# A change to a kernel

A Trainium2 kernel in Tile for eight cores. Each change is traced through the code before it is run; then its result is given, and at the end why.

## The inputs

From the reference program:

~~~python
kernel_name = 'mk_seq_postln_d1_jaxref_r4_91a93c'
~~~

The reference program's inputs, by name, type and shape, before any split over the cores:

~~~text
L0_attn_x: bfloat16 [16, 512, 256]
L0_attn_Wq: bfloat16 [256, 256]
L0_attn_Wk: bfloat16 [256, 256]
L0_attn_Wv: bfloat16 [256, 256]
L0_attn_gq: bfloat16 [16]
L0_attn_gk: bfloat16 [16]
L0_attn_Wo: bfloat16 [256, 256]
L0_attn_bo: bfloat16 [256]
L0_attn_ln_w: bfloat16 [256]
L0_attn_ln_b: bfloat16 [256]
L0_ffn_ln_gamma: bfloat16 [256]
L0_ffn_ln_beta: bfloat16 [256]
L0_ffn_mu: bfloat16 [256, 16, 16]
L0_ffn_scale: bfloat16 [1]
L0_ffn_w1: bfloat16 [16, 256, 64]
L0_ffn_b1: bfloat16 [16, 64]
L0_ffn_w2: bfloat16 [16, 64, 256]
L0_ffn_b2: bfloat16 [16, 256]
~~~

## The kernel

This version passes the check below. Parts that the changes do not touch are left out, as marked.

~~~python
import contextlib
import numpy as np
import ml_dtypes
from concourse import mybir, bass
from concourse.libnrt import get_dma_mask_from_physical, PhysicalAddress, logical_to_physical_core_id
A = mybir.ActivationFunctionType
O = mybir.AluOpType
X = mybir.AxisListType.X
BF = mybir.dt.bfloat16
F32 = mybir.dt.float32
THRESH = 0.29514
SHARP = 15.0
EPS = 1e-5
# ... lines 14 to 36 left out
class Counted:
    def __init__(self, eng):
        self.eng, self.cols = eng, 0
    def matmul(self, out, lhsT, rhs, **kw):
        self.cols += int(np.prod(rhs.shape[1:]))
        return self.eng.matmul(out, lhsT=lhsT, rhs=rhs, **kw)
    def transpose(self, out, in_, ident):
        self.cols += 128
        return self.eng.transpose(out, in_, ident)
def kernel(tc, ins, outs):
    nc = tc.nc
    I = {k.replace("L0_", ""): v for k, v in ins.items()}
    out = outs[0]
    x = I["attn_x"]
    V, S, G = nc.vector, nc.scalar, nc.gpsimd
    T = Counted(nc.tensor)
    ET_ = mybir.EngineType
    with contextlib.ExitStack() as es:
# ... lines 55 to 61 stand in the diff
        turn = {k: 0 for k in banks}
        def psum(kind, shape, dt):
            t = banks[kind][turn[kind] % 2]
            turn[kind] += 1
            n = int(np.prod(shape[1:]))
            ap = t[:] if dt == F32 else t[:].bitcast(dt)
            ap = ap[0:shape[0], 0:n]
            if len(shape) == 3:
                ap = ap.rearrange("p (a b) -> p a b", a=shape[1])
            elif len(shape) == 4:
                ap = ap.rearrange("p (a b c) -> p a b c", a=shape[1], b=shape[2])
            return ap
        def misc(shape, dt=F32):
            return psum("mi", shape, dt)
        def avt(shape, dt=F32):
            return psum("av", shape, dt)
        def big(shape, dt=F32):
            return psum("sc", shape, dt)
# ... lines 80 to 82 left out
        xt = [cp.tile([128, 4, 256], BF, name=f"x{b}") for b in range(2)]
# ... lines 84 to 87 left out
        wqk = cp.tile([128, 2, 512], BF, name="wqk")
        wv = cp.tile([128, 2, 256], BF, name="wv")
        wo = cp.tile([128, 2, 256], BF, name="wo")
        cols = cp.tile([128, 4], BF, name="cols")
        g16 = cp.tile([16, 2], BF, name="g16")
        nc.sync.dma_start(out=xt[0][:, 0:2, :], in_=xr[0][:, 0:2, :])
        S.dma_start(out=ct[:], in_=ctab[:, :])
        nc.sync.dma_start(out=wqk[:, :, 0:256], in_=I["attn_Wq"].rearrange("(k p) n -> p k n", p=128))
        S.dma_start(out=wqk[:, :, 256:512], in_=I["attn_Wk"].rearrange("(k p) n -> p k n", p=128))
        S.preload_act_table_set("natural_log_exp_and_others")
        with nc.allow_non_contiguous_dma(reason="small columns"):
            G.dma_start(out=cols[:, 0:2], in_=I["attn_ln_w"].rearrange("(k p) -> p k", p=128))
            G.dma_start(out=cols[:, 2:4], in_=I["attn_ln_b"].rearrange("(k p) -> p k", p=128))
            G.dma_start(out=g16[:, 0:1], in_=I["attn_gq"].rearrange("(p o) -> p o", o=1))
            G.dma_start(out=g16[:, 1:2], in_=I["attn_gk"].rearrange("(p o) -> p o", o=1))
        nc.sync.dma_start(out=xt[0][:, 2:4, :], in_=xr[0][:, 2:4, :])
# ... lines 104 to 106 left out
        nc.sync.dma_start(out=xt[1][:], in_=xr[1])
        nc.sync.dma_start_transpose(out=xTt[1][:], in_=x[1])
        wor = I["attn_Wo"].rearrange("(g q c d) n -> c q d g n", g=2, q=2, c=4, d=16)
        for c in range(4):
            for q in range(2):
                nc.sync.dma_start(out=wo[32 * c + 16 * q:32 * c + 16 * q + 16], in_=wor[c, q])
        rows = cp.tile([128, 3, 256], BF, name="rows")
        for i, k in enumerate(("attn_bo", "ffn_ln_gamma", "ffn_ln_beta")):
            nc.sync.dma_start(out=rows[:, i, :], in_=I[k].rearrange("(o d) -> o d", o=1).to_broadcast([128, 256]))
# ... lines 116 to 133 left out
        ident = ct[:, 0:128]
# ... lines 135 to 138 left out
        V.memset(epst[:], EPS)
        ones = cp.tile([128, 128], BF, name="ones")
        V.memset(ones[:], 1.0)
        mk = cp.tile([128, 6], F32, name="mk")
        V.tensor_copy(mk[:], ct[:, 256:262])
        colf = cp.tile([128, 4], F32, name="colf")
        mhalf = cp.tile([128, 8], F32, name="mhalf")
        G.memset(mhalf[:], -0.5)
        onesf = cp.tile([128, 128], F32, name="onesf")
        G.memset(onesf[:], 1.0)
# ... lines 149 to 151 left out
        for b in range(2):
            vp = cp.tile([128, 4, 2, 256], BF, name=f"vpad{b}")
            G.memset(vp[:].bitcast(U32), 0)
            vpad.append(vp)
        for b in range(2):
            h_ = cp.tile([128, 8, 32], BF, name=f"hbd{b}")
            G.memset(h_[:].bitcast(U32), 0)
            hbd.append(h_)
# ... lines 160 to 162 left out
        xb = [cp.tile([128, 4, 256], F32, name=f"xb{b}") for b in range(2)]
# ... lines 164 to 167 left out
        for k in range(2):
            for g in range(2):
                G.tensor_copy(wvp[:, k, 128 * g:128 * g + 128].rearrange("p (c q d) -> p q c d", c=4, q=2),
# ... lines 171 to 173 left out
        def newton(dst, src, n, pool=False):
            y = dst
            t = wk.tile([128, n], F32, name=f"nt{n}")
            V.tensor_scalar(y.bitcast(I32), src.bitcast(I32), 1, None, O.arith_shift_right)
            V.tensor_scalar(y.bitcast(I32), y.bitcast(I32), -1, 0x5F3759DF, O.mult, O.add)
            for _ in range(3):
                if pool:
                    G.tensor_tensor(t[:], y, y, O.mult)
                    G.tensor_tensor(t[:], t[:], src, O.mult)
                    G.tensor_scalar(t[:], t[:], -0.5, 1.5, O.mult, O.add)
                    G.tensor_tensor(y, t[:], y, O.mult)
                else:
                    V.tensor_tensor(t[:], y, y, O.mult)
                    V.scalar_tensor_tensor(t[:], t[:], -0.5, src, O.mult, O.mult)
                    V.scalar_tensor_tensor(y, t[:], 1.5, y, O.add, O.mult)
        def h16(ap):
            return ap.rearrange("p (h d) -> p h d", d=16)
        def prologue0():
            stats = cp.tile([128, 4, 6], F32, name="stats0")
            mv = cp.tile([128, 4, 2], F32, name="mv0")
            lv = cp.tile([128, 4], F32, name="lv0")
            rs = cp.tile([128, 4], F32, name="rs0")
            xh = wk.tile([128, 4, 256], BF, name="xh0", tag="t_xh", bufs=1)
            xnT = wk.tile([128, 2, 512], BF, name="xnT0", tag="t_xnT", bufs=1)
            sq = wk.tile([128, 4, 512], F32, name="sq0", tag="t_sq", bufs=1)
            ss = cp.tile([128, 128], F32, name="ss0")
            rn = cp.tile([128, 128], F32, name="rn0")
            qkh = wk.tile([128, 4, 512], BF, name="qkh0", tag="t_qkh", bufs=1)
            pqs = []
            def lnorm(h):
                for c in (2 * h, 2 * h + 1):
                    V.bn_stats(stats[:, c, :], xt[0][:, c, :])
                    V.bn_aggr(mv[:, c, :], stats[:, c, :])
                s2 = slice(2 * h, 2 * h + 2)
                S.activation(lv[:, s2], mv[:, s2, 1], A.Ln, bias=epst[:])
                S.activation(rs[:, s2], lv[:, s2], A.Exp, scale=-0.5)
                if h == 0:
                    V.tensor_copy(colf[:], cols[:])
            def project(h):
                for c in (2 * h, 2 * h + 1):
                    V.tensor_scalar(xh[:, c, :], xt[0][:, c, :], mv[:, c, 0:1], rs[:, c:c + 1], O.subtract, O.mult)
                for k in range(2):
                    tn = misc([128, 256], BF)
                    for ci in range(2):
                        T.transpose(tn[:, ci * 128:(ci + 1) * 128], xh[:, 2 * h + ci, k * 128:(k + 1) * 128], ident)
                    dst = xnT[:, k, h * 256:(h + 1) * 256]
                    if k == 0:
                        V.tensor_scalar(dst, tn[:], colf[:, 0:1], colf[:, 2:3], O.mult, O.add)
                    else:
                        S.activation(dst, tn[:], A.Identity, scale=colf[:, 1:2], bias=colf[:, 3:4])
                for ci in range(2):
                    c = 2 * h + ci
                    pq = (avt if h == 0 else misc)([128, 512])
                    for k in range(2):
                        T.matmul(pq[:], lhsT=xnT[:, k, c * 128:(c + 1) * 128], rhs=wqk[:, k, :], start=k == 0, stop=k == 1)
                    S.activation(sq[:, c, :], pq[:], A.Square)
                    pqs.append(pq)
            def norm(h):
                for c in (2 * h, 2 * h + 1):
                    V.tensor_reduce(ss[:, c * 32:(c + 1) * 32], h16(sq[:, c, :]), X, O.add)
                sl = slice(64 * h, 64 * h + 64)
                V.tensor_scalar_max(ss[:, sl], ss[:, sl], 1e-24)
                if h == 0:
                    S.activation(rn[:, sl], ss[:, sl], A.Ln)
                    S.activation(rn[:, sl], rn[:, sl], A.Exp, scale=-0.5)
                    S.preload_act_table(A.Sigmoid)
                else:
                    newton(rn[:, sl], ss[:, sl], 64)
                for ci in range(2):
                    c = 2 * h + ci
                    V.tensor_tensor(h16(qkh[:, c, :]), h16(pqs[2 * h + ci][:]),
                                    rn[:, c * 32:(c + 1) * 32].unsqueeze(2).to_broadcast([128, 32, 16]), O.mult)
            def back(h):
# ... lines 247 to 253 stand in the diff
                    for ci in range(2):
                        T.transpose(tk[:, g, ci * 128:(ci + 1) * 128], qkh[:, 2 * h + ci, 256 + g * 128:256 + (g + 1) * 128], ident)
                yield
                for g in range(2):
                    for p in range(2):
                        dk = kT[0][p][:, g, h * 256:(h + 1) * 256]
# ... lines 260 to 273 stand in the diff
                gm = cp.tile([128, 2], F32, name=f"gm{p}")
                V.tensor_scalar(gm[:], gc[:], mk[:, p:p + 1], None, O.mult)
                V.tensor_scalar(gqm[p][:], cu[:, 640:768], gm[:, 0:1], None, O.mult)
                V.tensor_scalar(gkm[p][:], cu[:, 640:768].rearrange("p (h d) -> p h d", d=16)[:, :, 0], gm[:, 1:2], None, O.mult)
        def values(b):
            for c2 in range(2):
                pg = misc([128, 2, 2, 8])
                for c in range(2):
                    cc = c2 * 2 + c
# ... lines 283 to 295 stand in the diff
                    sg = gk[:].rearrange("p c (h q) -> p c h q", q=2)[:, :, :, q].unsqueeze(3).to_broadcast([128, 2, 8, 16])
                    V.tensor_tensor(dst, sv, sg, O.mult)
                yield
        def gates(b):
            for g in range(2):
                pg = misc([128, 512])
                for p in range(2):
# ... lines 303 to 310 stand in the diff
            mv = cp.tile([128, 4, 2], F32, name="mv1")
            ve = cp.tile([128, 4], F32, name="ve1")
            rs = cp.tile([128, 4], F32, name="rs1")
            xh = wk.tile([128, 4, 256], BF, name="xh1", tag="t_xh", bufs=1)
            xhT = cp.tile([128, 4, 2, 128], BF, name="xhT1")
            xnT = wk.tile([128, 2, 512], BF, name="xnT1", tag="t_xnT", bufs=1)
# ... lines 317 to 358 stand in the diff
            t0 = th * 256
            sc = big([128, 2, 2, 256])
            for par in range(2):
                for jj in range(2):
                    j = jp * 2 + jj
                    T.matmul(sc[:, jj, par, :], lhsT=kT[b][par][32 * j:32 * j + 32, g, s * 128:(s + 1) * 128],
                             rhs=qT[b][par][32 * j:32 * j + 32, g, t0:t0 + 256], start=True, stop=True, tile_position=(32 * j, 0))
            rt = wk.tile([128, 2, 2, 256], BF, name="rt", tag="rt", bufs=14)
            S.activation(rt[:], sc[:], A.Sigmoid, scale=SHARP)
            return rt
        def gather(b, th, g, s, jp, rt):
            key = (b, th, g)
            if key not in avs:
                avs[key] = [avt([128, 512]), 0]
            av, n = avs[key]
            av = av[:, 0:256]
            for jj in range(2):
                for par in range(2):
                    c = 2 * jj + par
                    T.matmul(av[32 * c:32 * c + 32, :], lhsT=vpad[b][:, s, jp, g * 128 + 32 * c:g * 128 + 32 * c + 32],
                             rhs=rt[:, jj, par, :], start=n == 0, stop=n == 7, tile_position=(0, 32 * c))
            avs[key][1] = n + 1
            if n == 7:
                if g == 0:
                    st[b][f"coll{th}"] = cp.tile([128, 2, 256], BF, name=f"coll{b}{th}")
                V.tensor_tensor(st[b][f"coll{th}"][:, g, :], av[:], gs[b][:, g, th * 256:th * 256 + 256], O.mult)
        def post(b, th, tail=False):
            d = st[b]
            if th == 0:
                d["x1"] = cp.tile([128, 4, 256], F32, name=f"x1{b}")
                d["xn"] = cp.tile([128, 4, 256], BF, name=f"xn{b}")
# ... lines 390 to 428 stand in the diff
            if not dma:
                tp = misc([128, 2, 256], BF)
                for k in range(2):
                    for cc in range(2):
                        T.transpose(tp[:, k, cc * 128:(cc + 1) * 128], xu[:, cc, k * 128:(k + 1) * 128], ident)
                V.tensor_copy(d["xuT"][:, :, th * 256:th * 256 + 256], tp[:])
            else:
                for cc in range(2):
                    c = th * 2 + cc
                    nc.sync.dma_start_transpose(out=d["xuT"][:, :, c * 128:(c + 1) * 128], in_=xu[:, cc, :])
        def prep_mu():
# ... lines 440 to 445 stand in the diff
                    T.matmul(pn[:, sh:sh + 1], lhsT=m2[:, k, sh * 128:(sh + 1) * 128], rhs=ones[:, 0:1], start=k == 0, stop=k == 1)
            nm = wk.tile([128, 2], F32, name="nm")
# ... lines 448 to 459 stand in the diff
            yield
        def logT(dst, b, sh, stop=True):
            for k in range(2):
                T.matmul(dst, lhsT=mus[:, k, sh * 128:(sh + 1) * 128], rhs=st[b]["xuT"][:, k, :], start=k == 0, stop=stop and k == 1)
        def ffn_a(b, tail=False):
            d = st[b]
            xuT = d["xuT"]
            nr = wk.tile([128, 4], F32, name="nr")
            d["dr"] = dr = wk.tile([128, 4, 128], BF, name="dr")
            d["ncx"] = ncx = wk.tile([128, 2], F32, name="ncx")
            if tail:
                d["LT"] = LT = big([128, 2, 512])
                for sh in range(2):
                    logT(LT[:, sh, :], b, sh)
                V.tensor_reduce(ncx[:], LT[:], X, O.max, negate=True)
            else:
                for sh in range(2):
                    LT = misc([128, 512])
                    logT(LT[:], b, sh)
                    V.tensor_reduce(ncx[:, sh:sh + 1], LT[:], X, O.max, negate=True)
                    yield
            for c2 in range(2):
                L = misc([128, 2, 256])
                for c in range(2):
                    for k in range(2):
                        T.matmul(L[:, c, :], lhsT=xuT[:, k, (c2 * 2 + c) * 128:(c2 * 2 + c + 1) * 128], rhs=mus[:, k, :], start=k == 0, stop=k == 1)
                V.tensor_reduce(nr[:, c2 * 2:c2 * 2 + 2], L[:], X, O.max, negate=True)
                for c in range(2):
                    V.tensor_scalar(dr[:, c2 * 2 + c, :], ident, nr[:, c2 * 2 + c:c2 * 2 + c + 1], None, O.mult)
                yield
        def exp_mm(b, tail=False):
            d = st[b]
            if tail:
                LT = [d["LT"][:, 0, :], d["LT"][:, 1, :]]
            else:
                LT = []
                for sh in range(2):
                    t = misc([128, 512])
                    logT(t[:], b, sh)
                    LT.append(t[:])
            L2 = big([128, 2, 512])
            for sh in range(2):
                logT(L2[:, sh, :], b, sh, stop=False)
                T.matmul(L2[:, sh, :], lhsT=ones[:], rhs=d["dr"][:].rearrange("p c n -> p (c n)"), start=False, stop=True)
            d["LTs"], d["L2"] = LT, L2
        def exps(b):
            d = st[b]
            LT, L2 = d["LTs"], d["L2"]
            d["ET"] = wk.tile([128, 2, 512], BF, name="ET", bufs=1)
            d["CT"] = wk.tile([128, 2, 512], BF, name="CT", bufs=1)
            d["den"] = wk.tile([128, 2], F32, name="den")
            S.preload_act_table(A.Exp)
            for sh in range(2):
                S.activation(d["ET"][:, sh, :], LT[sh], A.Exp, bias=d["ncx"][:, sh:sh + 1], accum_out=d["den"][:, sh:sh + 1])
            S.activation(d["CT"][:], L2[:], A.Exp)
            S.preload_act_table(A.Sigmoid)
        def ffn_b(b, tail=False):
            d = st[b]
            ET, CT, den, xn = d["ET"], d["CT"], d["den"], d["xn"]
            rd = wk.tile([128, 2], F32, name="rd")
            E = wk.tile([128, 2, 4, 128], BF, name="E", bufs=1)
            V.reciprocal(rd[:], den[:])
            for sh in range(2):
                V.tensor_scalar(ET[:, sh, :], ET[:, sh, :], rd[:, sh:sh + 1], None, O.mult)
                if tail:
                    te = misc([128, 4, 128], BF)
                    for c in range(4):
                        T.transpose(te[:, c, :], ET[:, sh, c * 128:(c + 1) * 128], ident)
                    if sh == 0:
                        V.tensor_copy(E[:, sh], te[:])
                    else:
                        S.copy(E[:, sh], te[:])
            if not tail:
                nc.sync.dma_start_transpose(out=E[:].rearrange("p a c t -> p (a c) t"), in_=ET[:].rearrange("p a n -> p (a n)"))
            yield
            sT = wk.tile([128, 2, 256], BF, name="sT")
            for k in range(2):
                pst = misc([128, 256])
                for c in range(4):
                    T.matmul(pst[:].rearrange("p (a s) -> p a s", a=2), lhsT=xn[:, c, k * 128:(k + 1) * 128], rhs=E[:, :, c, :], start=c == 0, stop=c == 3)
                if tail and k == 1:
                    S.copy(sT[:, k, :], pst[:])
                else:
                    V.tensor_copy(sT[:, k, :], pst[:])
            yield
            hp = misc([128, 8, 32])
            T.matmul(hp[:].rearrange("p a b -> p (a b)"), lhsT=b1[:], rhs=sel8, start=True, stop=False, skip_group_check=True)
            for q in range(8):
                for k in range(2):
                    T.matmul(hp[:, q, :], lhsT=w1[:, k, 2 * q:2 * q + 2, :].rearrange("p a b -> p (a b)"), rhs=sT[:, k, 32 * q:32 * q + 32], start=False, stop=k == 1, skip_group_check=True)
            d["hp"] = hp
            cs = misc([128, 4])
            for c in range(4):
                for sh in range(2):
                    T.matmul(cs[:, c:c + 1], lhsT=CT[:, sh, c * 128:(c + 1) * 128], rhs=ones[:, 0:1], start=sh == 0, stop=sh == 1)
            d["rc"] = wk.tile([128, 4], F32, name="rc")
            V.reciprocal(d["rc"][:], cs[:])
            yield
        def erf(b):
            d = st[b]
            d["er"] = wk.tile([128, 8, 32], F32, name="er")
            S.activation(d["er"][:], d["hp"][:], A.Erf, scale=float(1.0 / np.sqrt(2.0)))
        def ffn_c(b, tail=False):
            d = st[b]
            er, hp, CT, rc, x1 = d["er"], d["hp"], d["CT"], d["rc"], d["x1"]
# ... lines 565 to 570 stand in the diff
            for q in range(8):
                r = 32 * (q % 4)
                T.matmul(so[r:r + 32, q // 4, :], lhsT=hbd[b][:, q, :], rhs=w2[:, q, :], start=False, stop=True, skip_group_check=True, tile_position=(0, r))
            sos = wk.tile([128, 2, 256], BF, name="sos")
# ... lines 575 to 596 stand in the diff
                r = arm.logical % 8
                if r == 0:
                    if slot == 0:
                        cc_.wait_entry_barrier(synchronizes=[every[b][:]])
                    cc_.wait_inc(cc_.sems[slot], 80, acquire=[every[b][:, :, c0 * 256:c1 * 256]])
                    continue
                dst = PhysicalAddress.from_phys(logical_to_physical_core_id(arm.logical - r))
                m = get_dma_mask_from_physical(int(arm) % 128, dst.phys)
                cc_.remote_dma(every[b][:, r - 1, c0 * 256:c1 * 256], fin[:, c0:c1, :].rearrange("p c d -> p (c d)"),
                               remote_sem=cc_.sems[slot], pid=dst.pnc, routing_id=dst.rid, dma_engine_mask=m)
        def store(b, c0, c1):
            fin = st[b]["fin"]
            nc.sync.dma_start(out=out[b].rearrange("(c p) d -> p c d", p=128)[:, c0:c1, :], in_=fin[:, c0:c1, :])
            for r in range(1, 8):
                nc.sync.dma_start(out=out[2 * r + b].rearrange("(c p) d -> p c d", p=128)[:, c0:c1, :],
                                  in_=every[b][:, r - 1, c0 * 256:c1 * 256].rearrange("p (c d) -> p c d", d=256))
        def run(gen):
            for _ in gen:
                pass
        def nx(gen):
            next(gen, None)
# ... lines 618 to 625 stand in the diff
        project(0)
        project(1)
        order = []
        for b in range(2):
            order += [(b, 0, g, s, jp) for g in range(2) for s in range(2) for jp in range(2)]
            order += [(b, 0, g, s, jp) for g in range(2) for s in range(2, 4) for jp in range(2)]
            order += [(b, 1, g, s, jp) for g in range(2) for s in range(4) for jp in range(2)]
        rts, done = {}, [0]
        def sc_(i):
            if i < 64:
                rts[i] = scores(*order[i])
        def av_(hi):
# ... lines 638 to 728 stand in the diff
        run(fb[1])
        erf(1)
        run(fc[1])
        with tc.collective(replica_groups=[list(range(8))], shared_outs=[every[1][:]], sems=2, stream="late") as cc_:
            send(cc_, 1, 0, 0, 2)
            send(cc_, 1, 1, 2, 4)
        store(1, 0, 2)
        store(1, 2, 4)
~~~

## The check

Each version is built for the chip and then run in the instruction-level simulator with its race detector on. The run must end, and the outputs must be finite and agree with the reference within bounds. A version can fail by a data race, a semaphore race, a deadlock, NaN or inf, wrong values, a read of memory that it has not written, or a refusal by the build. The simulator fills memory that was never written with NaN and refuses most reads of bytes that still belong to an earlier tile. Tile gives a tile its slot at its first write; tiles of one tag take their slots in the order in which the code first writes them, while other ready work may be reordered; a deadlock over slots is found when the kernel is built. The race detector takes semaphore waits and drains, with what follows from them, as order. Queue order serves between TensorE's matmuls and transposes, except in the row-tile case below; on another engine it does not order a compute instruction's write after an earlier compute instruction's read, whatever the distance. It also counts as data races, when nothing orders them, two engines on one PSUM bank and 32-partition quadrant, reads included; two matmuls from different row tiles of one tiling mode into one bank and quadrant; and two Pool instructions in which different Q7 cores both read or both write the same 16 partitions, the cores being counted from each operand's start partition. A wait on an engine's compute instruction covers its earlier compute instructions. Most reads of SBUF or PSUM bytes last written under another tensor's name are refused, padding included.

## Change 1, to the kernel above

~~~diff
--- before.py
+++ after.py
@@ -55,7 +55,7 @@
         cp = es.enter_context(tc.tile_pool(name="const", bufs=1))
         wk = es.enter_context(tc.tile_pool(name="work", bufs=2))
         ps = es.enter_context(tc.tile_pool(name="psum", bufs=1, space=bass.MemoryType.PSUM))
-        es.enter_context(tc.manual_schedule(engines={ET_.Activation, ET_.PE}))
+        es.enter_context(tc.manual_schedule(engines={ET_.Activation, ET_.PE, ET_.DVE, ET_.Pool}))
         banks = {"sc": [ps.tile([128, 1024], F32, name=f"sc{i}") for i in range(2)],
                  "av": [ps.tile([128, 512], F32, name=f"av{i}") for i in range(2)],
                  "mi": [ps.tile([128, 512], F32, name=f"mi{i}") for i in range(2)]}
@@ -247,7 +247,7 @@
                 if h == 0:
                     tq, tk = big([128, 2, 256], BF), big([128, 2, 256], BF)
                 else:
-                    tq, tk = avt([128, 2, 256], BF), avt([128, 2, 256], BF)
+                    tq, tk = misc([128, 2, 256], BF), misc([128, 2, 256], BF)
                 for g in range(2):
                     for ci in range(2):
                         T.transpose(tq[:, g, ci * 128:(ci + 1) * 128], qkh[:, 2 * h + ci, g * 128:(g + 1) * 128], ident)
@@ -260,14 +260,16 @@
                         V.tensor_scalar(dk, tk[:, g, :], mk[:, p:p + 1], mk[:, 4 + p:5 + p], O.mult, O.add)
                     for p in range(2):
                         dq = qT[0][p][:, g, h * 256:(h + 1) * 256]
-                        if h == 0:
+                        if h == 0 and g == 0:
                             S.activation(dq, tq[:, g, :], A.Identity, scale=mk[:, p:p + 1], bias=mk[:, 2 + p:3 + p])
                         else:
                             V.tensor_scalar(dq, tq[:, g, :], mk[:, p:p + 1], mk[:, 2 + p:3 + p], O.mult, O.add)
+                    yield
             return lnorm, project, norm, back
         def gate_consts():
-            pg = avt([128, 2])
+            pg = misc([128, 2])
             T.matmul(pg[:], lhsT=cu[0:16, 512:640], rhs=g16[:], start=True, stop=True)
+            yield
             gc = cp.tile([128, 2], F32, name="gc")
             V.tensor_copy(gc[:], pg[:])
             for p in range(2):
@@ -283,13 +285,13 @@
                     for g in range(2):
                         for p in range(2):
                             T.matmul(pg[:, c, g, :], lhsT=kT[b][p][:, g, cc * 128:(cc + 1) * 128], rhs=gkm[p][:], start=p == 0, stop=p == 1)
-                gk = wk.tile([128, 2, 16], F32, name="gk")
-                V.tensor_copy(gk[:], pg.rearrange("p c g h -> p c (g h)"))
                 pv = misc([128, 2, 256])
                 for c in range(2):
                     cc = c2 * 2 + c
                     for k in range(2):
                         T.matmul(pv[:, c, :], lhsT=xTt[b][:, k, cc * 128:(cc + 1) * 128], rhs=wvp[:, k, :], start=k == 0, stop=k == 1)
+                gk = wk.tile([128, 2, 16], F32, name="gk")
+                V.tensor_copy(gk[:], pg.rearrange("p c g h -> p c (g h)"))
                 for q in range(2):
                     dst = vpad[b][:, c2 * 2:c2 * 2 + 2, q, :].rearrange("p c (h q d) -> p c h q d", q=2, d=16)[:, :, :, q, :]
                     sv = pv.rearrange("p c (h q d) -> p c h q d", q=2, d=16)[:, :, :, q, :]
@@ -303,8 +305,10 @@
                     T.matmul(pg[:], lhsT=gqm[p][:], rhs=qT[b][p][:, g, :], start=p == 0, stop=p == 1)
                 V.tensor_copy(gs[b][:, g, :], pg[:])
                 yield
+        def resid(b):
             for c in range(4):
                 G.tensor_tensor(xb[b][:, c, :], xt[b][:, c, :], rows[:, 0, :], O.add)
+                yield
         def prologue1():
             b = 1
             stats = cp.tile([128, 4, 6], F32, name="stats1")
@@ -317,42 +321,61 @@
             for c in range(4):
                 V.bn_stats(stats[:, c, :], xt[b][:, c, :])
                 V.bn_aggr(mv[:, c, :], stats[:, c, :])
+                if c == 1:
+                    yield
             V.tensor_scalar(ve[:], mv[:, :, 1], EPS, None, O.add)
             G.tensor_tensor(rs[:], ve[:], mhalf[:, 0:4], O.pow)
             yield
             for c in range(4):
-                G.tensor_scalar(xh[:, c, :], xt[b][:, c, :], mv[:, c, 0:1], rs[:, c:c + 1], O.subtract, O.mult)
+                V.tensor_scalar(xh[:, c, :], xt[b][:, c, :], mv[:, c, 0:1], rs[:, c:c + 1], O.subtract, O.mult)
             nc.sync.dma_start_transpose(out=xhT[:].rearrange("p c k t -> p (c k) t"), in_=xh[:].rearrange("p c d -> p (c d)"))
             yield
             for k in range(2):
-                G.tensor_scalar(xnT[:, k, :].rearrange("p (c t) -> p c t", c=4), xhT[:, :, k, :], colf[:, k:k + 1], colf[:, 2 + k:3 + k], O.mult, O.add)
+                V.tensor_scalar(xnT[:, k, :].rearrange("p (c t) -> p c t", c=4), xhT[:, :, k, :], colf[:, k:k + 1], colf[:, 2 + k:3 + k], O.mult, O.add)
+            yield
             ss = cp.tile([128, 128], F32, name="ss1")
             rn = cp.tile([128, 128], F32, name="rn1")
             qr = wk.tile([128, 4, 512], F32, name="qr1", tag="t_sq", bufs=1)
             qkh = wk.tile([128, 4, 512], BF, name="qkh1", tag="t_qkh", bufs=1)
             qkT = cp.tile([128, 4, 4, 128], BF, name="qkT1")
-            for c in range(4):
-                pq = misc([128, 512])
-                for k in range(2):
-                    T.matmul(pq[:], lhsT=xnT[:, k, c * 128:(c + 1) * 128], rhs=wqk[:, k, :], start=k == 0, stop=k == 1)
-                V.tensor_copy(qr[:, c, :], pq[:])
-                sq = wk.tile([128, 512], BF, name="sq1")
-                G.tensor_tensor(sq[:], qr[:, c, :], qr[:, c, :], O.mult)
-                V.tensor_reduce(ss[:, c * 32:(c + 1) * 32], h16(sq[:]), X, O.add)
-                yield
-            for h in range(2):
+            sqs = {}
+            def red(c):
+                V.tensor_reduce(ss[:, c * 32:(c + 1) * 32], h16(sqs[c][:]), X, O.add)
+            def norm_h(h):
                 hs = slice(64 * h, 64 * h + 64)
                 V.tensor_scalar_max(ss[:, hs], ss[:, hs], 1e-24)
-                newton(rn[:, hs], ss[:, hs], 64, True)
+                newton(rn[:, hs], ss[:, hs], 64)
+            def mul_h(h):
                 for c in (2 * h, 2 * h + 1):
                     V.tensor_tensor(h16(qkh[:, c, :]), h16(qr[:, c, :]),
                                     rn[:, c * 32:(c + 1) * 32].unsqueeze(2).to_broadcast([128, 32, 16]), O.mult)
                 cs = slice(2 * h, 2 * h + 2)
                 nc.sync.dma_start_transpose(out=qkT[:, cs].rearrange("p c k t -> p (c k) t"), in_=qkh[:, cs, :].rearrange("p c d -> p (c d)"))
+            def split_h(h):
+                cs = slice(2 * h, 2 * h + 2)
                 for p in range(2):
                     for (dst, off, cc) in ((kT, 2, 4), (qT, 0, 2)):
-                        eng = G if p == 0 else V
-                        eng.tensor_scalar(dst[b][p][:, :, 256 * h:256 * h + 256].rearrange("p g (c t) -> p c g t", c=2), qkT[:, cs, off:off + 2, :], mk[:, p:p + 1], mk[:, cc + p:cc + p + 1], O.mult, O.add)
+                        V.tensor_scalar(dst[b][p][:, :, 256 * h:256 * h + 256].rearrange("p g (c t) -> p c g t", c=2), qkT[:, cs, off:off + 2, :], mk[:, p:p + 1], mk[:, cc + p:cc + p + 1], O.mult, O.add)
+            for c in range(4):
+                pq = misc([128, 512])
+                for k in range(2):
+                    T.matmul(pq[:], lhsT=xnT[:, k, c * 128:(c + 1) * 128], rhs=wqk[:, k, :], start=k == 0, stop=k == 1)
+                if c > 0:
+                    red(c - 1)
+                V.tensor_copy(qr[:, c, :], pq[:])
+                sqs[c] = wk.tile([128, 512], BF, name="sq1")
+                G.tensor_tensor(sqs[c][:], qr[:, c, :], qr[:, c, :], O.mult)
+                yield
+            red(3)
+            norm_h(0)
+            mul_h(0)
+            yield
+            norm_h(1)
+            mul_h(1)
+            yield
+            split_h(0)
+            yield
+            split_h(1)
             yield
         avs = {}
         def scores(b, th, g, s, jp):
@@ -390,39 +413,54 @@
                 d["xuT"] = cp.tile([128, 2, 512], BF, name=f"xuT{b}")
             coll = d[f"coll{th}"]
             xu = wk.tile([128, 2, 256], BF, name="xu")
+            py = misc([128, 2, 256])
+            for cc in range(2):
+                for g in range(2):
+                    T.matmul(py[:, cc, :], lhsT=coll[:, g, cc * 128:(cc + 1) * 128], rhs=wo[:, g, :], start=g == 0, stop=g == 1)
+            yield
+            z = wk.tile([128, 2, 256], F32, name="z")
+            stt = wk.tile([128, 2, 6], F32, name="stt")
+            mv = wk.tile([128, 2, 2], F32, name="mvz")
+            vv = wk.tile([128, 2, 2], F32, name="vv")
+            rr = wk.tile([128, 2, 2], F32, name="rr")
+            for cc in range(2):
+                V.tensor_tensor(z[:, cc, :], py[:, cc, :], xb[b][:, th * 2 + cc, :], O.add)
+                V.bn_stats(stt[:, cc, :], z[:, cc, :])
+                V.bn_aggr(mv[:, cc, :], stt[:, cc, :])
+            V.tensor_scalar(vv[:, :, 0], mv[:, :, 1], EPS, None, O.add)
+            V.tensor_scalar(vv[:, :, 1], mv[:, :, 1], 1.0 + EPS, EPS * EPS, O.mult, O.add)
+            G.tensor_tensor(rr[:], vv[:], mhalf[:, 0:4].rearrange("p (a b) -> p a b", a=2), O.pow)
+            yield
+            xg = wk.tile([128, 2, 256], F32, name="xg", bufs=1)
+            sq = wk.tile([128, 2], F32, name="sqs")
+            rn = wk.tile([128, 2], F32, name="rn2")
+            for cc in range(2):
+                V.scalar_tensor_tensor(xg[:, cc, :], z[:, cc, :], mv[:, cc, 0:1], rows[:, 1, :], O.subtract, O.mult)
             for cc in range(2):
                 c = th * 2 + cc
-                py = misc([128, 256])
-                for g in range(2):
-                    T.matmul(py[:], lhsT=coll[:, g, cc * 128:(cc + 1) * 128], rhs=wo[:, g, :], start=g == 0, stop=g == 1)
-                z = wk.tile([128, 256], F32, name="z")
-                V.tensor_tensor(z[:], py[:], xb[b][:, c, :], O.add)
-                stt = wk.tile([128, 6], F32, name="stt")
-                mv = wk.tile([128, 2], F32, name="mvz")
-                V.bn_stats(stt[:], z[:])
-                V.bn_aggr(mv[:], stt[:])
-                vv = wk.tile([128, 2], F32, name="vv")
-                V.tensor_scalar(vv[:, 0:1], mv[:, 1:2], EPS, None, O.add)
-                V.tensor_scalar(vv[:, 1:2], mv[:, 1:2], 1.0 + EPS, EPS * EPS, O.mult, O.add)
-                rr = wk.tile([128, 2], F32, name="rr")
-                G.tensor_tensor(rr[:], vv[:], mhalf[:, 0:2], O.pow)
-                xg = wk.tile([128, 256], F32, name="xg")
-                V.scalar_tensor_tensor(xg[:], z[:], mv[:, 0:1], rows[:, 1, :], O.subtract, O.mult)
                 xn = d["xn"][:, c, :]
-                V.scalar_tensor_tensor(xn, xg[:], rr[:, 1:2], rows[:, 2, :], O.mult, O.add)
-                junk = wk.tile([128, 256], F32, name="junk")
-                sq = wk.tile([128, 1], F32, name="sqs")
+                V.scalar_tensor_tensor(xn, xg[:, cc, :], rr[:, cc, 1:2], rows[:, 2, :], O.mult, O.add)
+                junk = wk.tile([128, 256], BF, name="junk")
                 if tail:
-                    S.activation(junk[:], xn, A.Square, accum_out=sq[:])
+                    S.activation(junk[:], xn, A.Square, accum_out=sq[:, cc:cc + 1])
                 else:
-                    V.scalar_tensor_tensor(junk[:], xn, 1.0, xn, O.mult, O.mult, accum_out=sq[:])
-                V.tensor_scalar_max(sq[:], sq[:], 1e-24)
-                rn = wk.tile([128, 1], F32, name="rn2")
-                G.tensor_tensor(rn[:], sq[:], mhalf[:, 0:1], O.pow)
-                V.tensor_scalar(xu[:, cc, :], xn, rn[:], None, O.mult)
-                G.tensor_scalar(d["x1"][:, c, :], z[:], mv[:, 0:1], rr[:, 0:1], O.subtract, O.mult)
+                    V.scalar_tensor_tensor(junk[:], xn, 1.0, xn, O.mult, O.mult, accum_out=sq[:, cc:cc + 1])
+            V.tensor_scalar_max(sq[:], sq[:], 1e-24)
+            G.tensor_tensor(rn[:], sq[:], mhalf[:, 0:2], O.pow)
+            yield
+            for cc in range(2):
+                c = th * 2 + cc
+                V.tensor_scalar(xu[:, cc, :], d["xn"][:, c, :], rn[:, cc:cc + 1], None, O.mult)
+                if not tail:
+                    G.tensor_scalar(d["x1"][:, c, :], z[:, cc, :], mv[:, cc, 0:1], rr[:, cc, 0:1], O.subtract, O.mult)
+            d["xu"] = xu
+            if tail:
+                nb = wk.tile([128, 2], F32, name="nb")
+                V.scalar_tensor_tensor(nb[:], mv[:, :, 0], -1.0, rr[:, :, 0], O.mult, O.mult)
                 yield
-            d["xu"] = xu
+                for cc in range(2):
+                    S.activation(d["x1"][:, th * 2 + cc, :], z[:, cc, :], A.Identity, scale=rr[:, cc, 0:1], bias=nb[:, cc:cc + 1])
+            yield
         def post_t(b, th, dma=False):
             d = st[b]
             xu = d["xu"]
@@ -440,6 +478,7 @@
             V.tensor_copy(sclf[:], scl[:])
             m2 = wk.tile([128, 2, 256], BF, name="m2")
             G.tensor_tensor(m2[:], mu[:], mu[:], O.mult)
+            yield
             pn = misc([128, 2])
             for sh in range(2):
                 for k in range(2):
@@ -448,12 +487,14 @@
             V.tensor_scalar_max(nm[:], pn[:], 1e-24)
             rm = wk.tile([128, 2], F32, name="rm")
             G.tensor_tensor(rm[:], nm[:], mhalf[:, 0:2], O.pow)
+            yield
             V.tensor_scalar(rm[:], rm[:], sclf[:], None, O.mult)
-            yield
             dg = wk.tile([128, 2, 128], F32, name="dgm")
+            for sh in range(2):
+                V.tensor_scalar(dg[:, sh, :], ident, rm[:, sh:sh + 1], None, O.mult)
+            yield
             pr = misc([128, 256])
             for sh in range(2):
-                V.tensor_scalar(dg[:, sh, :], ident, rm[:, sh:sh + 1], None, O.mult)
                 T.matmul(pr[:, sh * 128:(sh + 1) * 128], lhsT=onesf[:], rhs=dg[:, sh, :], start=True, stop=True)
             for k in range(2):
                 V.tensor_tensor(mus[:, k, :], mu[:, k, :], pr[:], O.mult)
@@ -565,6 +606,7 @@
             for i in range(2):
                 V.scalar_tensor_tensor(hbd[b][64 * i:64 * i + 64, :, 16 * i:16 * i + 16], er[64 * i:64 * i + 64, :, 16 * i:16 * i + 16], 1.0,
                                        hp[64 * i:64 * i + 64, :, 16 * i:16 * i + 16], O.add, O.mult)
+            yield
             so = misc([128, 2, 256])
             for sh in range(2):
                 T.matmul(so[:, sh, :], lhsT=sel16[:, sh * 128:(sh + 1) * 128], rhs=b2[:], start=sh == 0, stop=False, skip_group_check=True)
@@ -575,22 +617,27 @@
             V.tensor_scalar(sos[:], so[:], 0.5, None, O.mult)
             yield
             d["fin"] = fin = cp.tile([128, 4, 256], BF, name=f"fin{b}")
-            for c in range(4):
-                po = avt([128, 256]) if tail and c % 2 else misc([128, 256])
-                for sh in range(2):
-                    T.matmul(po[:], lhsT=CT[:, sh, c * 128:(c + 1) * 128], rhs=sos[:, sh, :], start=sh == 0, stop=sh == 1)
-                z = wk.tile([128, 256], F32, name="z2")
-                V.scalar_tensor_tensor(z[:], po[:], rc[:, c:c + 1], x1[:, c, :], O.mult, O.add)
-                stt = wk.tile([128, 6], F32, name="stt2")
-                mv = wk.tile([128, 2], F32, name="mvz2")
-                V.bn_stats(stt[:], z[:])
-                V.bn_aggr(mv[:], stt[:])
-                vv = wk.tile([128, 1], F32, name="vv2")
-                V.tensor_scalar(vv[:], mv[:, 1:2], EPS, None, O.add)
-                rr = wk.tile([128, 1], F32, name="rr2")
-                G.tensor_tensor(rr[:], vv[:], mhalf[:, 0:1], O.pow)
-                V.tensor_scalar(fin[:, c, :], z[:], mv[:, 0:1], rr[:], O.subtract, O.mult)
+            for h in range(2):
+                po = misc([128, 2, 256])
+                for ci in range(2):
+                    c = 2 * h + ci
+                    for sh in range(2):
+                        T.matmul(po[:, ci, :], lhsT=CT[:, sh, c * 128:(c + 1) * 128], rhs=sos[:, sh, :], start=sh == 0, stop=sh == 1)
+                z = wk.tile([128, 2, 256], F32, name="z2")
+                stt = wk.tile([128, 2, 6], F32, name="stt2")
+                mv = wk.tile([128, 2, 2], F32, name="mvz2")
+                vv = wk.tile([128, 2], F32, name="vv2")
+                rr = wk.tile([128, 2], F32, name="rr2")
+                for ci in range(2):
+                    c = 2 * h + ci
+                    V.scalar_tensor_tensor(z[:, ci, :], po[:, ci, :], rc[:, c:c + 1], x1[:, c, :], O.mult, O.add)
+                    V.bn_stats(stt[:, ci, :], z[:, ci, :])
+                    V.bn_aggr(mv[:, ci, :], stt[:, ci, :])
+                V.tensor_scalar(vv[:], mv[:, :, 1], EPS, None, O.add)
+                G.tensor_tensor(rr[:], vv[:], mhalf[:, 0:2], O.pow)
                 yield
+                for ci in range(2):
+                    V.tensor_scalar(fin[:, 2 * h + ci, :], z[:, ci, :], mv[:, ci, 0:1], rr[:, ci:ci + 1], O.subtract, O.mult)
         def send(cc_, b, slot, c0, c1):
             fin = st[b]["fin"]
             for arm in tc.SwitchCoreId([ET_.Pool], n=128):
@@ -618,8 +665,10 @@
         warm = cp.tile([128, 512], BF, name="warm")
         V.memset(warm[:].bitcast(U32), 0)
         wp = big([128, 2, 512])
-        for i in range(9):
-            T.matmul(wp[:, i % 2, :], lhsT=warm[:, 0:128], rhs=warm[:], start=True, stop=True)
+        def heat(n):
+            for i in range(n):
+                T.matmul(wp[:, i % 2, :], lhsT=warm[:, 0:128], rhs=warm[:], start=True, stop=True)
+        heat(9)
         lnorm, project, norm, back = prologue0()
         lnorm(0)
         lnorm(1)
@@ -638,91 +687,83 @@
             while done[0] < min(hi, 64):
                 gather(*order[done[0]], rts.pop(done[0]))
                 done[0] += 1
-        def nothing():
-            pass
-        def spin(n, dst=None):
+        def spin(n, dst):
             for _ in range(n):
                 nc.tensor.matmul(dst, lhsT=warm[:, 0:128], rhs=warm[:, 0:256], start=False, stop=True, skip_group_check=True)
-        p1 = prologue1()
-        nx(p1)
-        nx(p1)
-        for i in range(20):
-            T.matmul(wp[:, i % 2, :], lhsT=warm[:, 0:128], rhs=warm[:], start=True, stop=True)
+        def idle_av():
+            if done[0] < 64:
+                key = order[done[0]][:3]
+                bank = avs[key][0] if key in avs else banks["av"][turn["av"] % 2][:]
+            else:
+                bank = banks["av"][turn["av"] % 2][:]
+            return bank[:, 256:512]
+        heat(20)
         norm(0)
         b0 = back(0)
         nx(b0)
         nx(b0)
+        spin(12, banks["av"][1][:, 256:512])
         sc_(0)
-        norm(1)
+        nx(b0)
         plan = {}
         def at(slot, fn, *args):
             plan.setdefault(slot, []).append((fn, args))
-        v0, v1, ga0, ga1, pm = values(0), values(1), gates(0), gates(1), prep_mu()
-        bk = back(1)
+        def seq(gen, *slots):
+            for i in slots:
+                at(i, nx, gen)
+        at(0, norm, 1)
+        gcs = gate_consts()
+        seq(gcs, 2, 3)
+        p1 = prologue1()
+        seq(p1, 2, 3, 5, 11, 13)
+        seq(back(1), 5, 5, 6)
+        v0, v1 = values(0), values(1)
+        seq(v0, 7, 9)
+        seq(resid(0), 6, 7, 8, 9)
+        seq(gates(0), 11, 12)
+        seq(p1, 14, 16, 18, 20, 22, 24, 27, 30)
+        seq(resid(1), 22, 23, 24, 25)
+        pm = prep_mu()
+        seq(pm, 12, 17, 19, 21)
         po = {(b, th): post(b, th, (b, th) == (1, 1)) for b in range(2) for th in range(2)}
+        seq(po[0, 0], 22, 23, 25, 28)
+        at(28, post_t, 0, 0, True)
+        seq(v1, 32, 33)
+        seq(gates(1), 34, 35)
+        seq(po[0, 1], 36, 37, 39, 41)
+        at(42, post_t, 0, 1)
         fa = [ffn_a(0), ffn_a(1, True)]
         fb = [ffn_b(0), ffn_b(1, True)]
         fc = [ffn_c(0), ffn_c(1, True)]
-        at(0, gate_consts)
-        at(5, nx, bk)
-        at(5, nx, bk)
-        for i in (8, 9, 10, 11, 12):
-            at(i, nx, p1)
-        at(12, nx, v0)
-        at(13, nx, v0)
-        at(14, nx, ga0)
-        at(15, nx, ga0)
-        at(15, nx, ga0)
-        at(17, nx, pm)
-        at(19, nx, pm)
-        at(21, nx, po[0, 0])
-        at(22, nx, po[0, 0])
-        at(22, nx, po[0, 0])
-        at(23, post_t, 0, 0, True)
-        at(27, nx, v1)
-        at(28, nx, v1)
-        for i in (29, 30, 30):
-            at(i, nx, ga1)
-        at(35, nx, po[0, 1])
-        at(36, nx, po[0, 1])
-        at(36, nx, po[0, 1])
-        at(41, post_t, 0, 1)
-        for i in (43, 44, 45, 46, 46):
-            at(i, nx, fa[0])
-        at(48, exp_mm, 0)
-        at(48, exps, 0)
-        at(48, nx, fb[0])
-        at(51, nx, po[1, 0])
-        at(52, nx, po[1, 0])
-        at(52, nx, po[1, 0])
-        at(53, post_t, 1, 0, True)
-        at(54, nx, fb[0])
-        at(56, nx, fb[0])
-        at(57, erf, 0)
-        at(59, nx, fc[0])
-        for i in (61, 62, 63, 63):
-            at(i, nx, fc[0])
+        seq(fa[0], 44, 45, 46, 47)
+        at(49, exp_mm, 0)
+        at(49, exps, 0)
+        seq(fb[0], 50, 53, 55)
+        at(56, erf, 0)
+        seq(po[1, 0], 51, 52, 54, 57)
+        at(58, post_t, 1, 0, True)
+        seq(fc[0], 57, 58, 60, 62, 63)
         for i in range(64):
-            early = []
-            for fn, args in early:
-                fn(*args)
             sc_(i + 1)
             T.cols = 0
             for fn, args in plan.get(i, []):
                 fn(*args)
-            if i >= 14 and i % 2 == 0:
-                av_(min(i, 4 * (i - 13)))
-            key = order[done[0] - 1][:3] if done[0] else None
-            if key and avs[key][1] < 8 and T.cols < 500:
-                spin(2 if T.cols < 250 else 1, avs[key][0][:, 256:512])
-            elif i < 5:
-                spin(3, banks["av"][1][:, 256:512])
+            if i >= 10 and i % 2 == 0:
+                n0 = done[0]
+                av_(min(i, 4 * (i - 9)))
+            need = 560 if i < 10 else 330
+            if T.cols < need:
+                spin(-(-(need - T.cols) // 256), idle_av())
         with tc.collective(replica_groups=[list(range(8))], shared_outs=[every[0][:]], sems=1) as cc_:
             send(cc_, 0, 0, 0, 4)
         store(0, 0, 4)
         av_(64)
+        nx(po[1, 1])
+        nx(po[1, 1])
+        nx(po[1, 1])
+        nx(po[1, 1])
+        post_t(1, 1)
         run(po[1, 1])
-        post_t(1, 1)
         run(fa[1])
         exp_mm(1, True)
         exps(1)
~~~

### Trace

1. Hunks in order.
 - `manual_schedule` gains DVE and Pool: code order becomes queue order there.
 - `back`: for h=1, tq/tk move from the av banks to mi; `h == 0 and g == 0` narrows the ScalarE branch; a `yield` is added inside `for g`.
 - `gate_consts`: misc bank, now a generator.
 - `values`: the gk copy moves after the pv matmuls. `resid` is split out of `gates`.
 - `prologue1`: Pool work goes to VectorE, more steps, `sqs` dict.
 - `post`: batched over two chunks, four or five steps; `xg` bufs=1; `junk` BF.
 - `prep_mu`: yields moved, dg computed earlier.
 - `ffn_c`: a yield, and po batched in pairs.
 - `heat`, `idle_av`, a new plan, a new start-up order.

2. DVE and Pool in code order: can a queue wait on something behind it? Such a cycle needs a slot or PSUM region whose last accessor is written after the new tile's first write. `t_sq` (bufs=1): sq0 is last read in `norm(1)` at slot 0; qr1 is first written at p1's fifth step, slot 13. `t_qkh`: qkh0 is last read by the `back(1)` transposes at slot 5; qkh1 is written at slot 20. `sq1` has two slots, and `red(c - 1)` precedes the write of `sqs[c]`. `xg` (bufs=1) lives in one step. `rt` has 14 buffers: at i=10 tiles 0 to 11 are live, then `av_(4)` frees four; at i=12 tiles 4 to 13 are live. No backward wait appears in these.

3. mi rotation: is a bank retaken before its last read? `gate_consts` writes pg at slot 2 and reads it at 3, with no misc call between. `back(1)` takes both mi banks at slot 5 and reads them at 5 and 6; `norm(1)` read pqs[2], pqs[3] at slot 0, earlier. In `values`, pg and pv are two successive takes, so the later gk copy still reads its own bank. py is taken at 22, read at 23. In `ffn_b`, hp then cs are taken at 55; `erf` at 56 and `ffn_c` at 57 read hp; so takes hp's bank at 58. These close.

4. sc rotation at start-up, where the new yield matters. `psum` picks `banks[kind][turn[kind] % 2]` and then increments. Let wp be take n. `heat` reuses wp without a take. `back(0)` makes `tq, tk = big(...), big(...)`: takes n+1 and n+2. The next `big` call is the one in `scores`, take n+3. Parity of n+3 equals parity of n+1, so scores(0) gets tq's tile, whatever n is.

5. What remains to be read of tq at that point? The body of `back(0)` is: transposes, `yield`, then `for g` with a `yield` at the end of each trip. The driver is:
 - first `nx(b0)`: transposes;
 - second `nx(b0)`: g=0 only, reading tq[:, 0, :] and tk[:, 0, :];
 - `spin(12, banks["av"][1][:, 256:512])`: an av bank only;
 - `sc_(0)`: scores on take n+3;
 - third `nx(b0)`: g=1, reading `tk[:, 1, :]` and `tq[:, 1, :]`.
 Before the change the second `nx` ran both g trips, so nothing was left to read.

6. Do the bytes overlap? tq is [128, 2, 256] bf16 at the start of the tile: 1024 bytes per partition, with g=1 at bytes 512 to 1023. scores writes `sc[:, jj, par, :]` as fp32; jj=0, par=0 covers elements 0 to 255, bytes 0 to 1023, on all 128 partitions. It covers tq entirely, with `start=True`, so it overwrites.

7. Could the scheduler reorder the g=1 read ahead of the scores? The read is written after the matmul in code order, touches the same PSUM tile, and so carries a true read-after-write dependence. PE and DVE are now both manual. Tile will make VectorE wait for the matmuls, and VectorE then reads score bits. There is no race and no deadlock here: scores(0) needs only g=0 of qT and kT, written by the second `nx`. The bytes are written and belong to the same tile, so no unwritten or foreign-tile read arises.

8. What are the numbers? Each fp32 score seen as two bf16 values gives a plausible high half and a low half made of mantissa bits 0 to 15. The low half's exponent field is mantissa bits 7 to 14. Scores are sums of products of bf16 values, whose exact terms reach well below 2^-18, so those bits are roughly uniform; all ones occurs about once in 256. The slice `tq[:, 1, :]` holds 128 low halves on each of 128 partitions, 16384 in all, so about 64 are expected to be inf or NaN. Others are as large as 1e38.

9. Where do they go? `V.tensor_scalar(dq, tq[:, g, :], mk[:, p:p + 1], ..., O.mult, O.add)` writes qT[0][p][:, 1, 0:256]. A NaN stays NaN; inf stays inf, or becomes NaN if its mask is 0. Scores of (0, 0, g=1, ...) contract over these rows, so whole columns become NaN; the sigmoid passes them to rt, the gather to coll, and post to the outputs. `gates(0)` also multiplies qT[0][p][:, 1, :] against gqm. VectorE has no clamp in this path.

10. Is tk spared? It sits on take n+2; `sc_(1)`, take n+4, is the first to retake it and is written in the loop after the third `nx`. Hence only q of group 1, first half, is damaged.

11. Remaining places. `spin` accumulates zeros (`warm`) into av columns 256 to 511, outside `av[:, 0:256]`, without `start`; both av banks were written in full by `project(0)`. back(1) retakes neither sc nor av. `resid(0)` ends at 9, before z at 23; `resid(1)` ends at 25, before 52. Batched `pow` operands on Pool are SBUF tiles of equal shapes. `values(0)` ends at 9, before the first gather at 10; gates(0) ends at 12, before index 11 reaches n=7 at i=12. In the tail, the four `nx(po[1, 1])` run through the nb step, xu is complete, and `post_t(1, 1)` follows; the trailing `run` writes x1 before `ffn_c`. These stay intact.

12. Forecast: the certain fault on every schedule is the g=1 read of tq after scores(0) took its tile. The data are finite garbage plus, by the bit count, dozens of NaN or inf patterns, which should show before any comparison. Wrong finite values remain the runner-up, should the low bits happen to miss the all-ones exponent.

Verdict before the run: it produces NaN or inf (chance of passing: 4 in 100).

### Result

The version produced NaN or inf.

~~~text
concourse.bass_interp.WorkerFailure: Worker process crashed during simulation: 1 (exit code 1), 2 (exit code 1), 3 (exit code 1), 4 (exit code 1), 5 (exit code 1), 6 (exit code 1), 7 (exit code 1), 8 (exit code 1)
Worker 1 raised bass_rust.NonfiniteError: sc1_106 has 67 nan elements, 0.2044677734375%
(The other workers' errors are in this exception's `raised`, and on stderr.)
~~~

## Trying a fix

Steps 4 to 9 found it. `sc1_106` is tq's tile, since wp took `sc0`. 67 NaN at 0.2044677734375% means 32768 elements, the 128 by 256 slice `tq[:, 1, :]`; step 8 foresaw about 64. A repair must keep scores(0) off a tile that the third `nx(b0)` still reads.

~~~diff
--- before.py
+++ after.py
@@ -246,5 +246,6 @@
             def back(h):
                 if h == 0:
-                    tq, tk = big([128, 2, 256], BF), big([128, 2, 256], BF)
+                    tqk = big([128, 4, 2, 256], BF)
+                    tq, tk = tqk[:, 0, :, :], tqk[:, 2, :, :]
                 else:
                     tq, tk = misc([128, 2, 256], BF), misc([128, 2, 256], BF)
~~~

One take holds tq and tk, each in its own 2 KiB bank, 4096 bytes in all. scores(0) now gets the tile that only `heat` wrote, and scores(1) retakes tqk's tile after the third `nx(b0)`, so scores still start early. Heat precedes the transposes in the TensorE queue, and scores(0) waits for their readers, so the row tiles stay ordered. The shifted parity is uniform. Remaining risks are the four-dimensional view and a fault hidden behind the NaN. Chance of passing: 85 in 100.

The patched version passed the check.

The pass bears out the cause and the cure: scores(0) no longer overwrites unread q, on this check only, as the patched version was not run on a chip. That wp took `sc0` assumes no left-out line takes a `big` bank earlier; `sc1_106` supports it. The early start of scores(0) is kept. Given up: tq and tk no longer sit in separate tiles, so scores(1) waits for both group 1 reads. By the code, swapping `sc_(0)` and the third `nx(b0)` would also mend it, but would give up that early start; it was not run.

## Why change 1 failed

The deciding rule comes from the code: a read that stands after an overwrite of the same tile in code order gets the overwriting data, and Tile's waits then enforce that order instead of exposing it. Before the change, one `nx` ran both groups ahead of `sc_(0)`, which protected the same banks.

On a chip the q values would already be gone as well, so qT would be filled from score bits: real harm, not run.

The trace in hindsight. The forecast was right. Steps 4 to 6 decided it: the parity of the bank takes, the unread half of tq after the second `nx(b0)`, and the bytes that scores(0) overwrites. The first result settles step 8's estimate, which rested on the low bits being roughly uniform, and step 12's doubt that the exponent pattern might be missed. It also shows that the check stopped at the read of the bank, before the spread described in step 9. That run did not test step 11's remaining places; the patched version passed with them unchanged, so no second fault was hidden there from this check.

To carry over. When a `yield` splits code that reads tiles which are handed out in rotation and reused, count the takes made between the resumptions and check which unread bytes a later take overwrites.
